# A change to a kernel

A Trainium2 kernel in raw Bass. Each change is traced through the code before it is run; then its result is given, and at the end why.

## The inputs

From the reference program:

~~~python
kernel_name = 'mk_recurrent_d1_jaxref_r8_78caa7'
~~~

The reference program's inputs, by name, type and shape:

~~~text
L0_attn_hidden_states: float32 [2, 1024, 512]
L0_attn_in_proj_w: float32 [10304, 512]
L0_attn_conv_weight: float32 [6144, 4]
L0_attn_conv_bias: float32 [6144]
L0_attn_dt_bias: float32 [64]
L0_attn_A_log: float32 [64]
L0_attn_D: float32 [64]
L0_attn_norm_weight: float32 [4096]
L0_attn_out_proj_w: float32 [512, 4096]
L0_ffn_lora_A: float32 [8, 16, 512]
L0_ffn_lora_B: float32 [8, 512, 16]
L0_ffn_W: float32 [512, 512]
L0_ffn_bias: float32 [512]
L0_ffn_lora_weights: float32 [8]
~~~

## The kernel

This version passes the check below. Parts that the changes do not touch are left out, as marked.

~~~python
from contextlib import ExitStack
import concourse.bass as bass
from concourse import mybir
F32 = mybir.dt.float32
F32R = mybir.dt.float32r
ALU = mybir.AluOpType
ACT = mybir.ActivationFunctionType
P = 128
BATCH, SEQ, DM = 2, 1024, 512
HEADS, HD, NS, GROUPS, TAPS = 64, 64, 128, 8, 4
INNER = HEADS * HD
GC = INNER // GROUPS
GH = HEADS // GROUPS
CONV = INNER + 2 * GROUPS * NS
KT = DM // P
XT = GC // P
MT = XT + 2
BLK = 512
NCH = SEQ // P
CPB = BLK // P
NBLK = SEQ // BLK
# ... lines 22 to 24 left out
A_LOG_MAX = 88.7
EXP_ZERO = -200.0
# ... lines 27 to 35 stand in the diff
        self.engine, self.passed = engine, {}
    def wait_ge(self, sem, n):
        if n > self.passed.get(sem.name, 0):
            self.passed[sem.name] = n
            self.engine.wait_ge(sem, n)
# ... lines 41 to 44 left out
def inner(i):
    return (NCH - 1) * (i // NCH) + min(i % NCH, NCH - 2) + 1
# ... lines 47 to 53 stand in the diff
    return (1, 0, 3, 2, 5, 4) if nb == NB // 2 else tuple(range(MT))
def conv_no(nb, m):
    return nb * MT + tile_order(nb).index(m)
def conv_early(i):
    nb, r = i // CPB + 1, i % CPB
    return nb * MT + 2 * r - 1 if r and nb < NB else None
# ... lines 60 to 64 left out
def tile_of(k):
    nb, at = divmod(k, MT)
    m = tile_order(nb)[at]
    g, blk = nb // NBLK % GROUPS, nb % NBLK
    return nb, m, blk, g * MT + m
def finished(i):
    u = i - DRAIN
    return u // (NCH * GROUPS) * NCH + u % NCH if u >= 0 and group(u) % GROUPS == GROUPS - 1 else None
# ... lines 73 to 76 left out
def build(nc, hidden, w_in_t, conv_w, conv_b, dt_bias, a_log, d_skip, norm_w, w_out_t,
          lora_a, lora_b_t, w_ffn_t, ffn_bias, lora_w, out):
    ctx = ExitStack()
    with ctx:
# ... lines 81 to 88 left out
        ffn_d = nc.dram_tensor("ffn_d", [BATCH, NCH, P, DM], F32).ap()
# ... lines 90 to 95 left out
        wgate_hi = sb("wgate_hi", [P, KT, GC], F32R)
        wgate_lo = sb("wgate_lo", [P, KT, GC], F32R)
        wout_hi = sb("wout_hi", [P, XT, DM], F32R)
        wout_lo = sb("wout_lo", [P, XT, DM], F32R)
# ... lines 100 to 106 left out
        skip = sb("skip", [P, GC])
        xw = sb("xw", [P, GC])
# ... lines 109 to 112 left out
        sgate = sb("sgate", [P, CPB, CPB, P])
        cpre = [sb(f"cpre{i}", [P, GH, P]) for i in range(2)]
        ynt_hi = sb("ynt_hi", [P, XT, P], F32R)
        ynt_lo = sb("ynt_lo", [P, XT, P], F32R)
        state = [sb(f"state{i}", [NS, GC]) for i in range(2)]
        prefix_dt = sb("prefix_dt", [P, NCH, P])
        total_bc = sb("total_bc", [P, NCH * HEADS])
        io = sb("io", [P, DM])
# ... lines 121 to 141 left out
        turned_x, ps_g = bank("turned_x"), bank("ps_g")
        ps_gate, ps_out, ps_y, ps_s = bank("ps_gate"), bank("ps_out"), bank("ps_y"), bank("ps_s")
# ... lines 144 to 150 stand in the diff
            landed_stage0 landed_stage1 scaled hi_dt lo_dt hi_cx lo_cx hi_cbc lo_cbc hi_gate lo_gate
            hi_out lo_out
            mm_conv tap0 tail edge_in edge_sum taps silu
            landed_decay0 landed_decay1 landed_decay2
            landed_rows0 landed_rows1 st_rows10 st_rows11 st_rows00 st_rows01
            mm_t dtx scan last xw mm_bt b_tok mm_g M skip cpre mm_gate sgate mm_in mm_u
# ... lines 157 to 163 left out
        ffn_st = [S["ffn_st0"], S["ffn_st1"]]
        st_xn = [S["st_xn0"], S["st_xn1"], S["st_xn2"], S["st_xn3"]]
        landed_xn = [S["landed_xn0"], S["landed_xn1"]]
# ... lines 167 to 175 left out
        lora_a_sb, lora_b_sb, lora_bs_sb, bias_sb = (scratch[:, i * DM:(i + 1) * DM] for i in range(4))
        room = xc[0][:, :, :].rearrange("p m c -> p (m c)")
        ffn_raw = room[:, 0:KT * DM].rearrange("p (t c) -> p t c", t=KT)
        dt_raw = room[:, KT * DM:KT * (DM + P)].rearrange("p (t c) -> p t c", t=KT)
        def in_cols(a, n):
            return w_in_t[:, a:a + n].rearrange("(t p) c -> p t c", p=P)
        def staged(at, cols):
# ... lines 183 to 188 stand in the diff
        def gate_of(m):
            return sgate[:, :, m % CPB, :] if m // CPB % 2 == 0 else sgate[:, m % CPB, :, :]
        def turns(ps):
            return ps[:, :].rearrange("p (t c) -> p t c", t=KT)
        def chunk_cols(c):
            return slice(c * P, (c + 1) * P)
        def block_cols(c):
            return chunk_cols(c % CPB)
        RATES = [(1, 0), (1, 1), (0, 0), (0, 1)]
        def rate_rooms(q):
            b, j = RATES[q]
            if j == 0:
                return [decay[1][:, 0:BLK], decay[1][:, BLK:], decay[2][:, 0:BLK], decay[2][:, BLK:]]
            if b == 0:
# ... lines 203 to 209 stand in the diff
            return n if n < 6 else None
        block = ctx.enter_context(nc.Block())
        @block.sync
        def _(e):
            w = Waits(e)
            def norm_fetch(t):
                b, c = token(t)
                if t >= NCH:
                    w.wait_ge(S["turn_x"], t - NCH + 1)
                e.dma_start(out_sum[:, c, :], hidden[b, c * P:(c + 1) * P, :]).then_inc(landed_x[c], 16)
# ... lines 220 to 243 left out
            def rate(q, part):
                if part == 4:
                    rate_store(q)
                if part == 5:
                    rate_totals(q)
            def fetch_conv_x(g):
                at = 0 if g == 0 else 1
# ... lines 251 to 269 left out
            def fetch_out(g):
                w.wait_ge(S["hi_gate"], XT * (g + 1))
                w.wait_ge(S["lo_gate"], XT * (g + 1))
                e.dma_start(staged(0, DM), w_out_t[g % GROUPS * GC:(g % GROUPS + 1) * GC, :].rearrange(
                    "(t p) c -> p t c", p=P)).then_inc(landed_stage[0], 16)
            def fetch_decays(i):
                b, c = batch(i), i % NCH
                w.wait_ge(S["mm_in"], i - 2)
                if i in (1, 2):
                    w.wait_ge(S["mm_pt"], 3)
                    w.wait_ge(S["dstart"], 3)
                    w.wait_ge(st_rows[0, 0], 16)
                w.wait_ge(st_decays[b, c // CPB], 16)
                g = group(i) % GROUPS
                e.dma_start(decay[i % 3][:, :], decays_d[b, c, g * GH:(g + 1) * GH, :].rearrange(
                    "h i -> (h i)").partition_broadcast(P)).then_inc(landed_decay[i % 3], 16)
# ... lines 286 to 304 left out
            def reload_prefix(i):
# ... lines 306 to 312 left out
                e.dma_start(total_bc[:, c * HEADS:(c + 1) * HEADS],
                            totals_d[1, c].partition_broadcast(P)).then_inc(landed_prefix[c], 16)
            def fetch_last(f):
# ... lines 316 to 322 left out
                w.wait_ge(ffn_st[0], 16 * NCH)
                w.wait_ge(ffn_st[1], 16 * NCH)
                e.dma_start(io[:, :], ffn_d[b, c]).then_inc(S["landed_io"], 16)
                e.dma_start(x_again[:, :], hidden[b, c * P:(c + 1) * P, :]).then_inc(S["landed_io"], 16)
            def store(f):
                b, c = f // NCH, f % NCH
                w.wait_ge(S["fin2"], f + 1)
# ... lines 330 to 373 stand in the diff
                    for c in ((0, 1), (2,), (3,), ())[r]:
                        fetch_normed(blk * CPB + c)
                if i + 1 < N and (i + 1) % NCH:
                    fetch_rows(i + 1)
                if i > 0 and finished(i - 1) is not None:
                    store(finished(i - 1))
# ... lines 380 to 391 left out
            w.wait_ge(S["stored"], 16 * TOK)
# ... lines 393 to 396 left out
            for j in range(NBLK):
                w.wait_ge(st_prefix[j], 16)
                w.wait_ge(ffn_st[j], 16 * NCH)
        @block.scalar
        def _(e):
            w = Waits(e)
            def split_hi(hi, raw, tiles, done):
                for t in tiles:
# ... lines 405 to 412 stand in the diff
                                 ACT.Copy).then_inc(S["hi_gate"], 1)
            def split_conv_x(g, tiles):
                if g == 0:
                    w.wait_ge(landed_stage[0], 16)
                else:
                    w.wait_ge(landed_stage[1], 48 * g)
                    w.wait_ge(S["mm_conv"], (2 * g - 1) * MT + XT)
                split_hi(wconv_hi[:, :, 0:GC], staged(0 if g == 0 else 1, GC), tiles, S["hi_cx"])
            def split_conv_bc(g, tiles):
                w.wait_ge(landed_stage[1], 32 + 48 * g)
                if g > 0:
                    w.wait_ge(S["mm_conv"], 2 * g * MT)
                split_hi(wconv_hi[:, :, GC:], staged(1, 2 * NS), tiles, S["hi_cbc"])
            def conv(k):
                nb, m, blk, tile = tile_of(k)
                ps, acc = ps_conv[k % 2], xc[nb % 2][:, m, :]
                tap = convw_sb[:, tile, TAPS - 1:TAPS]
                w.wait_ge(S["mm_conv"], k + 1)
                if blk == 0:
                    w.wait_ge(S["edge_sum"], (TAPS - 1) * (nb // NBLK))
                    e.activation(tails[:, m, :], ps[:, BLK - TAPS + 1:], ACT.Copy).then_inc(S["tail"], 1)
                w.wait_ge(S["par"], 128)
                if nb == 0:
                    w.wait_ge(S["ffn_wh"], KT)
                    w.wait_ge(S["ffn_lo"], KT)
                elif nb == 1:
                    w.wait_ge(S["biased"], TOK)
                else:
                    w.wait_ge(S["mm_in"], CPB * (nb - 1))
                    w.wait_ge(S["skip"], CPB * (nb - 1))
                first = 0
                if blk:
                    first = TAPS - 1
                    w.wait_ge(S["edge_sum"], (TAPS - 1) * (nb // NBLK + 1))
                    for c in range(first):
                        e.activation(acc[:, c:c + 1], ps[:, c:c + 1], ACT.Identity, bias=edge[:, m, c:c + 1], scale=tap)
                e.activation(acc[:, first:], ps[:, first:], ACT.Identity, bias=convb_sb[:, tile, 0:1],
                             scale=tap).then_inc(S["tap0"], 1)
            def silu(k):
                nb, m, blk, tile = tile_of(k)
                w.wait_ge(S["taps"], taps_done(k))
                e.activation(xc[nb % 2][:, m, :], xc[nb % 2][:, m, :], ACT.Silu).then_inc(S["silu"], 1)
            def rate(q, part):
                b, j = RATES[q]
                zs, es, us, ds = rate_rooms(q)
                if part == 0:
                    w.wait_ge(S["mm_dt"], q + 1)
                    w.wait_ge(S["par"], 128)
                    if q == 2:
# ... lines 462 to 464 left out
                        w.wait_ge(st_totals[1, 0], 16)
                        w.wait_ge(st_prefix[0], 16)
# ... lines 467 to 472 stand in the diff
                    w.wait_ge(S["absz"], q + 1)
                    e.activation(es, es, ACT.Exp).then_inc(S["e"], 1)
# ... lines 475 to 483 left out
                elif part == 5:
# ... lines 485 to 488 left out
                    e.activation(prefix_dt[:, j * CPB:(j + 1) * CPB, :],
                                 ps_s[:, :].rearrange("p (c i) -> p c i", i=P), ACT.Copy).then_inc(S["pt"], 1)
            def norm_hi(t):
# ... lines 492 to 494 left out
                if t >= NCH:
                    w.wait_ge(S["mm_dt"], 1 + c // CPB)
                    w.wait_ge(st_xn[c % CPB], 32 if c < CPB else 64)
                e.activation(xn_hi[:, :, chunk_cols(c)], turns(ps), ACT.Copy).then_inc(S["hi"], 1)
            e.dma_start(loraw_sb[:, :], lora_w).then_inc(S["lora_par"], 16)
            for dst, src in [(dtb_sb[0:HEADS, :], dt_bias), (dtb_sb[HEADS:P, :], dt_bias),
                             (nega_sb[0:HEADS, :], a_log), (nega_sb[HEADS:P, :], a_log),
# ... lines 502 to 537 stand in the diff
                left = BATCH * GROUPS - 1 - g
                if 0 <= m < N and conv_late(m) is not None:
                    conv(conv_late(m))
                if 0 <= m < N and conv_late(m) is not None:
# ... lines 542 to 548 stand in the diff
                    w.wait_ge(S["mm_bt"], inner(i))
                    w.wait_ge(S["mm_u"], inner(i) - 1)
                    e.activation(b_tok[:, :], ps_g[:, 0:P], ACT.Copy).then_inc(S["b_tok"], 1)
                if u >= 0:
# ... lines 553 to 557 left out
                    e.activation(mean_square[:, u % 2:u % 2 + 1], ps_g[:, 2 * P:2 * P + 1], ACT.Identity, bias=eps[:, :],
                                 scale=1.0 / GC).then_inc(S["var2"], 1)
                if 0 <= m < N:
# ... lines 561 to 566 left out
                    e.activation(square[:, :], ps_y[:, :], ACT.Square).then_inc(S["square"], 1)
                if i < N and conv_early(i) is not None:
                    conv(conv_early(i))
# ... lines 570 to 585 stand in the diff
                    if at == 5 and left:
                        split_gate(g + 1, (2, 3))
                    if at == 0:
                        w.wait_ge(landed_stage[0], 48 + 32 * g)
                        w.wait_ge(S["par"], 128)
                        for t in range(XT):
                            tile = g % GROUPS * XT + t
                            e.activation(staged(0, DM)[:, t, :], staged(0, DM)[:, t, :], ACT.Copy,
                                         scale=normw_sb[:, tile:tile + 1]).then_inc(S["scaled"], 1)
                    if at == 2 and left:
                        split_conv_x(g + 1, range(KT))
                    if at == 4 and left:
# ... lines 598 to 607 stand in the diff
            def stats_of(t):
                b, c = token(t)
# ... lines 610 to 615 left out
                e.tensor_scalar(rstd[:, c:c + 1], mean_var[:, c, 1:2], EPS, None, ALU.add).then_inc(S["var"], 1)
# ... lines 617 to 622 left out
            def norm_lo(t):
                b, c = token(t)
                cols = chunk_cols(c)
                ps = turned[t % 2]
                w.wait_ge(S["hi"], t + 1)
                if t >= NCH:
                    w.wait_ge(S["mm_dt"], 1 + c // CPB)
                    w.wait_ge(st_xn[c % CPB], 32 if c < CPB else 64)
                e.tensor_tensor(xn_lo[:, :, cols], turns(ps), xn_hi[:, :, cols].bitcast(F32),
                                ALU.subtract).then_inc(S["lo"], 1)
            def taps(k):
                nb, m, blk, tile = tile_of(k)
                ps, acc = ps_conv[k % 2], xc[nb % 2][:, m, :]
                w.wait_ge(S["tap0"], k + 1)
                for d in range(1, TAPS):
                    w.wait_ge(S["taps"], taps_done(k - 1) + d - 1 if d > 1 else 0)
                    e.scalar_tensor_tensor(acc[:, d:], ps[:, 0:BLK - d], convw_sb[:, tile, TAPS - 1 - d:TAPS - d],
                                           acc[:, d:], ALU.mult, ALU.add).then_inc(S["taps"], 1)
            def rate(q, part):
# ... lines 642 to 654 left out
                elif part == 3:
# ... lines 656 to 659 left out
                    e.tensor_tensor(ds, ds, es, ALU.subtract).then_inc(S["dt"], 1)
                    w.wait_ge(S["dt"], 2 * q + 1)
                    e.scalar_tensor_tensor(ds, zs, 0.0, ds, ALU.max, ALU.add).then_inc(S["dt"], 1)
# ... lines 663 to 665 left out
                elif part == 4:
# ... lines 667 to 675 left out
                    e.tensor_tensor_scan(ds[heads, :], es[heads, :], zs[heads, :], 0.0, ALU.mult,
                                         ALU.add).then_inc(S["pfx"], 1)
            for s in range(STEPS):
                if s < TOK:
# ... lines 680 to 715 stand in the diff
                if 0 <= m < N and conv_late(m) is not None:
                    taps(conv_late(m))
                if i < N:
# ... lines 719 to 722 left out
                    if b == 0:
                        w.wait_ge(S["pt"], 3 + c // CPB)
# ... lines 725 to 732 left out
                    e.tensor_tensor_scan(d[:, :], d[:, :], eye8[:, :, :].rearrange("p h i -> p (h i)"), 0.0,
                                         ALU.mult, ALU.add).then_inc(S["scan"], 1)
                    if c < NCH - 1:
                        w.wait_ge(S["scan"], i + 1)
                        w.wait_ge(S["xw"], inner(i) - 1)
# ... lines 738 to 743 stand in the diff
                if 0 <= m < N:
                    w.wait_ge(S["mm_in"], m + 1)
                    w.wait_ge(S["skip"], m + 1)
                    e.tensor_tensor(ps_y[:, :], ps_y[:, :], skip[:, :], ALU.add).then_inc(S["y"], 1)
                if 0 <= m < N and cm < NCH - 1:
                    new = state[(group(m) + cm) % 2]
                    w.wait_ge(S["mm_u"], inner(m))
                    w.wait_ge(S["sdec"], decayed(m - 1) if m > 0 else 0)
                    if cm > 0:
                        e.tensor_tensor(new[:, :], ps_s[:, :], new[:, :], ALU.add).then_inc(S["state"], 1)
# ... lines 754 to 763 stand in the diff
                    e.tensor_tensor(turns(ps_y), turns(ps_y), gate_of(m), ALU.mult).then_inc(S["yg"], 1)
                if u >= 0:
# ... lines 766 to 768 left out
                    if group(u) % GROUPS == 0:
                        if batch(u) > 0:
                            w.wait_ge(S["stored"], 16 * (u % NCH + 1))
                        e.tensor_scalar(acc, ps_out[:, :], scale, None, ALU.mult).then_inc(S["osum"], 1)
                    else:
                        w.wait_ge(S["osum"], u - NCH + 1)
                        e.scalar_tensor_tensor(acc, ps_out[:, :], scale, acc, ALU.mult, ALU.add).then_inc(S["osum"], 1)
                if 0 <= m < N:
                    w.wait_ge(S["hi2"], m + 1)
                    w.wait_ge(S["mm_out"], m)
                    e.tensor_tensor(ynt_lo[:, :, :], turns(ps_y), ynt_hi[:, :, :].bitcast(F32),
                                    ALU.subtract).then_inc(S["lo2"], 1)
                if i < N and conv_early(i) is not None:
                    taps(conv_early(i))
                if i < N:
                    w.wait_ge(S["scan"], i + 1)
                    w.wait_ge(S["mm_g"], i + 1)
                    w.wait_ge(S["last"], inner(i))
# ... lines 787 to 794 stand in the diff
            def split_lo(lo, raw, hi, tiles, done):
                for t in tiles:
                    e.tensor_tensor(lo[:, t, :], raw[:, t, :], hi[:, t, :].bitcast(F32), ALU.subtract).then_inc(done, 1)
            def split_gate(g, tiles):
                for t in tiles:
                    cols = chunk_cols(t)
                    w.wait_ge(S["hi_gate"], XT * g + t + 1)
                    e.tensor_tensor(wgate_lo[:, :, cols], staged(0, GC)[:, :, cols], wgate_hi[:, :, cols].bitcast(F32),
                                    ALU.subtract).then_inc(S["lo_gate"], 1)
            def split_conv_x(g, tiles):
                for t in tiles:
                    w.wait_ge(S["hi_cx"], KT * g + t + 1)
                    split_lo(wconv_lo[:, :, 0:GC], staged(0 if g == 0 else 1, GC), wconv_hi[:, :, 0:GC], [t], S["lo_cx"])
            def split_conv_bc(g, tiles):
                for t in tiles:
                    w.wait_ge(S["hi_cbc"], KT * g + t + 1)
                    split_lo(wconv_lo[:, :, GC:], staged(1, 2 * NS), wconv_hi[:, :, GC:], [t], S["lo_cbc"])
            def split_out(g, tiles):
                for t in tiles:
                    w.wait_ge(S["hi_out"], XT * g + t + 1)
                    split_lo(wout_lo, staged(0, DM), wout_hi, [t], S["lo_out"])
            def edges(g):
                tiles = slice(g % GROUPS * MT, (g % GROUPS + 1) * MT)
                w.wait_ge(S["tail"], MT * (g + 1))
                w.wait_ge(S["tap0"], MT * (2 * g + 1))
                w.wait_ge(S["par"], 128)
                for d in range(TAPS - 1, 0, -1):
# ... lines 822 to 827 left out
                    e.tensor_tensor(edge[:, :, 0:d], edge_in[:, :, 0:d], before,
                                    ALU.add).then_inc(S["edge_sum"], 1)
# ... lines 830 to 834 left out
            def fin_multiply(f):
# ... lines 836 to 842 stand in the diff
                acc = out_sum[:, c, :]
                w.wait_ge(S["fin1"], f + 1)
                e.tensor_tensor(acc, acc, x_again[:, :], ALU.add).then_inc(S["fin2"], 1)
# ... lines 846 to 851 left out
            e.memset(eps[:, :], EPS).then_inc(S["half"], 1)
# ... lines 853 to 872 stand in the diff
                if u >= 0:
                    col = slice(u % 2, u % 2 + 1)
# ... lines 875 to 877 left out
                if i < N:
                    g, at = divmod(i, NCH)
# ... lines 880 to 897 left out
                if 0 <= m < N:
                    bm, cm, gm = batch(m), m % NCH, group(m) % GROUPS
                    w.wait_ge(S["square"], m + 1)
                    e.tensor_tensor(square[:, 0:2 * P], square[:, 0:2 * P], square[:, 2 * P:], ALU.add).then_inc(S["sum1"], 1)
                    w.wait_ge(S["sum1"], m + 1)
                    w.wait_ge(S["mm_ssq"], m)
                    e.tensor_tensor(square_sum[:, :], square[:, 0:P], square[:, P:2 * P], ALU.add).then_inc(S["sum2"], 1)
                    if cm < NCH - 2:
                        new, dec = state[(group(m) + cm) % 2], state[(group(m) + cm + 1) % 2]
                        w.wait_ge(S["state"], inner(m))
                        if bm == 0:
                            w.wait_ge(S["pt"], 3 + (cm + 1) // CPB)
# ... lines 910 to 917 left out
                if i < N:
                    nb, gi = i // CPB, group(i) % GROUPS
# ... lines 920 to 926 stand in the diff
                if i < N and i % NCH == 0:
                    edges(group(i))
                if f is not None:
# ... lines 930 to 932 left out
        def _(e):
            w = Waits(e)
            def passes(ps, a, b, n, second, third, done):
                (a_hi, a_lo), (b_hi_, b_lo_) = a, b
                for t in range(n):
                    e.matmul(ps, a_hi(t), b_hi_(t), start=t == 0, stop=False)
                second()
                for t in range(n):
                    e.matmul(ps, a_lo(t), b_hi_(t), start=False, stop=False)
                third()
                for t in range(n - 1):
                    e.matmul(ps, a_hi(t), b_lo_(t), start=False, stop=False)
                e.matmul(ps, a_hi(n - 1), b_lo_(n - 1), start=False, stop=True).then_inc(done, 1)
            def xn_cols(cols):
                return lambda t: xn_hi[:, t, cols], lambda t: xn_lo[:, t, cols]
            def weights(hi, lo, cols):
                return lambda t: hi[:, t, cols], lambda t: lo[:, t, cols]
            def turn_x(t):
                b, c = token(t)
                src, ps = out_sum[:, c, :], turned[t % 2]
# ... lines 953 to 958 left out
            def conv(k):
                nb, m, blk, tile = tile_of(k)
                g = nb // NBLK
                ready = NCH + (blk + 1) * CPB
                if m < XT:
                    w.wait_ge(S["hi_cx"], KT * (g + 1))
                else:
                    w.wait_ge(S["hi_cbc"], KT * (g + 1))
                w.wait_ge(S["hi"], ready)
                if nb >= NB // 2:
                    w.wait_ge(landed_xn[blk], 32 * CPB)
                def w_lo_ready():
                    w.wait_ge(S["lo_cx"] if m < XT else S["lo_cbc"], KT * (g + 1))
                def xn_lo_ready():
                    w.wait_ge(S["lo"], ready)
                w.wait_ge(S["taps"], taps_done(k - 2))
                passes(ps_conv[k % 2][:, :], weights(wconv_hi, wconv_lo, chunk_cols(m)),
                       xn_cols(slice(blk * BLK, (blk + 1) * BLK)), KT, w_lo_ready, xn_lo_ready, S["mm_conv"])
            def rate(q, part):
                b, j = RATES[q]
                if part == 0:
                    ready = (0 if b == 1 else NCH) + (j + 1) * CPB
# ... lines 981 to 1023 stand in the diff
                w.wait_ge(S["dtx"], i)
                w.wait_ge(S["xw"], inner(i - 1) if i > 0 else 0)
                for t in range(XT):
# ... lines 1027 to 1044 stand in the diff
                xb, cc = xc[i // CPB % 2], block_cols(i % NCH)
                cm, gm = m % NCH, group(m)
                if u >= 0:
                    gu = group(u)
                    w.wait_ge(S["z"], len(RATES))
                    w.wait_ge(S["osum"], u)
                    w.wait_ge(S["hi2"], u + 1)
                    w.wait_ge(S["hi_out"], XT * (gu + 1))
                    passes(ps_out[:, :], (lambda t: ynt_hi[:, t, :], lambda t: ynt_lo[:, t, :]),
                           weights(wout_hi, wout_lo, slice(0, DM)), XT,
                           lambda: w.wait_ge(S["lo2"], u + 1), lambda: w.wait_ge(S["lo_out"], XT * (gu + 1)),
                           S["mm_out"])
# ... lines 1057 to 1063 stand in the diff
                        w.wait_ge(S["state"], inner(m - 1))
                        w.wait_ge(S["cpre"], later(m))
                        before, c_left = state[(gm + cm - 1) % 2], cpre[(later(m) - 1) % 2]
                    for two in range(0, GH, 2):
                        for h in (two, two + 1):
                            y_h = ps_y[h % 2 * HD:(h % 2 + 1) * HD, h // 2 * P:(h // 2 + 1) * P]
# ... lines 1070 to 1083 left out
                if i < N and i % NCH < NCH - 1:
                    w.wait_ge(S["silu"], conv_no(i // CPB, XT) + 1)
                    w.wait_ge(S["M"], i)
                    w.wait_ge(S["var2"], u if u >= 0 else 0)
                    w.wait_ge(S["lo"], TOK)
                    e.transpose(ps_g[:, 0:P], xb[:, XT, cc], eye).then_inc(S["mm_bt"], 1)
                if i < N and conv_early(i) is not None:
# ... lines 1091 to 1100 stand in the diff
                    e.matmul(ps_s[:, :], b_tok[:, :], xw[:, :], start=True, stop=True).then_inc(S["mm_u"], 1)
                if i < N and conv_late(i) is not None:
                    conv(conv_late(i))
                if i + 1 < N:
                    turn_xc(i + 1)
                if i < N:
                    w.wait_ge(S["silu"], conv_no(i // CPB, XT + 1) + 1)
# ... lines 1108 to 1145 left out
~~~

## The check

Each version is built for the chip and then run in the instruction-level simulator with its race detector on. The run must end, and the outputs must be finite and agree with the reference within bounds. A version can fail by a data race, a semaphore race, a deadlock, NaN or inf, wrong values, a read of memory that it has not written, or a refusal by the build. The simulator fills memory that was never written with NaN and refuses most reads of bytes that still belong to an earlier tile.

## Change 1, to the kernel above

~~~diff
--- before.py
+++ after.py
@@ -27,9 +27,9 @@
 NB = GROUPS * NBLK * BATCH
 N = NB * CPB
 TOK = BATCH * NCH
-LAG = 4
 DRAIN = 2
-STEPS = TOK + LAG
+CONV_AT, GATE_AT = 14, 20
+STEPS = GATE_AT + CPB + 1
 TURN = N // 2 - NCH + 1
 class Waits:
     def __init__(self, engine):
@@ -47,7 +47,10 @@
 def later(i):
     return (NCH - 1) * (i // NCH) + i % NCH
 def gated(i):
-    return range(0, CPB) if i == 0 else range(i + CPB - 1, min(i + CPB, N))
+    return range(i + CPB - 1, min(i + CPB, N)) if i > 0 else ()
+def linear_at(s):
+    t = s - 3 if s < CONV_AT - 1 else s - 4
+    return t if 0 <= t < TOK and s != CONV_AT - 1 else None
 def decayed(i):
     return (NCH - 2) * (i // NCH) + min(i % NCH, NCH - 3) + 1
 def tile_order(nb):
@@ -144,7 +147,7 @@
         turned = [turned_x, ps_g]
         S = {name: sem(name) for name in """
             lora_par par eye loraw lora_b stat mv var half rstd norm turn_x hi lo
-            wffn landed_ffn landed_dt mm_ffn ffn_wl ffn_wh ffn_lo biased ffn_act ffn_st0 ffn_st1
+            wffn landed_ffn landed_dt mm_ffn ffn_wl ffn_wh ffn_lo biased ffn_copy ffn_act landed_bias ffn_st0 ffn_st1
             nega mm_dt z absz e u negc lnu ru cru dt da dexp zero ecopy estart dstart pfx mm_pt pt
             st_decays10 st_decays11 st_decays00 st_decays01 st_totals10 st_totals11 st_totals00 st_totals01
             st_prefix0 st_prefix1 landed_totals0 landed_totals1
@@ -183,6 +186,8 @@
             return stage[at][:, 0:KT * cols].rearrange("p (t c) -> p t c", t=KT)
         def token(t):
             return 1 - t // NCH, t % NCH
+        ffn_room = [skip, xw]
+        dt_hi, dt_lo = ynt_hi, ynt_lo
         ffn_out = [sgate[:, i, :, :].rearrange("p t i -> p (t i)") for i in range(2)]
         def gate_slot(k):
             return sgate[:, k % CPB, :, :] if k // CPB % 2 == 0 else sgate[:, :, k % CPB, :]
@@ -203,7 +208,7 @@
                 return [out_sum[:, c, :] for c in range(CPB, NCH)]
             return [io[:, :], x_again[:, :], prefix_dt[:, CPB:, :].rearrange("p c i -> p (c i)"), square[:, :]]
         def rate_part(s):
-            return [(q, s - at) for q, at in ((0, 6), (1, 10), (2, 14), (3, 18)) if 0 <= s - at < 7 and s < STEPS]
+            return [(q, s - at) for q, at in ((0, 6), (1, 10), (2, 13), (3, 17)) if 0 <= s - at < 7]
         def part_of(q, n):
             if RATES[q][0] == 1:
                 return n if n < 3 else n - 1 if n > 3 else None
@@ -330,44 +335,45 @@
                 e.dma_start(out[b, c * P:(c + 1) * P, :], out_sum[:, c, :]).then_inc(S["stored"], 16)
             norm_fetch(0)
             norm_fetch(1)
-            for dst, src in ((lora_a_sb, lora_a), (lora_b_sb, lora_b_t), (bias_sb, ffn_bias.partition_broadcast(P))):
+            for dst, src in ((lora_a_sb, lora_a), (lora_b_sb, lora_b_t)):
                 e.dma_start(dst, src).then_inc(S["wffn"], 16)
+            norm_fetch(2)
+            norm_fetch(3)
             e.dma_start(ffn_raw, w_ffn_t.rearrange("(t p) c -> p t c", p=P)).then_inc(S["landed_ffn"], 16)
             for i in range(2):
                 e.dma_start(dt_raw[:, :, i * HEADS:(i + 1) * HEADS],
                             in_cols(INNER + CONV, HEADS)).then_inc(S["landed_dt"], 16)
-            for t in range(2, NCH):
+            e.dma_start(bias_sb, ffn_bias.partition_broadcast(P)).then_inc(S["landed_bias"], 16)
+            for t in range(4, NCH):
                 norm_fetch(t)
             fetch_conv_x(0)
             fetch_conv_bc(0)
             for s in range(STEPS):
                 if 1 <= s <= NCH:
                     norm_fetch(s - 1 + NCH)
-                if s >= LAG:
-                    t = s - LAG
+                t = linear_at(s - 2)
+                if t is not None:
                     b, c = token(t)
-                    w.wait_ge(S["ffn_act"], t + 1)
-                    e.dma_start(ffn_d[b, c], ffn_out[t % 2]).then_inc(ffn_st[c % 2], 16)
+                    w.wait_ge(S["biased"], t + 1)
+                    e.dma_start(ffn_d[b, c], ffn_out[t % 2]).then_inc(ffn_st[t % 2], 16)
                 if 4 <= s < NCH + 4:
                     keep_normed(s - 4)
                 for q, n in rate_part(s):
-                    rate(q, part_of(q, n) if q < 3 else 0)
-                if s == 3 + KT:
+                    rate(q, part_of(q, n))
+                if s == 9:
                     fetch_gate(0)
-                if s == 8 + KT:
+                if s == 13:
                     fetch_conv_x(1)
-            fetch_decays(0)
-            fetch_out(0)
+                if s == 18:
+                    fetch_out(0)
+                if s == 19:
+                    fetch_decays(0)
             for i in range(N + DRAIN):
                 f = finished(i)
                 g, at = divmod(i, NCH)
                 left = BATCH * GROUPS - 1 - g
                 if i + 1 < N:
                     fetch_decays(i + 1)
-                if i == 2:
-                    rate(3, 4)
-                if i == 3:
-                    rate(3, 5)
                 if 0 <= i - TURN < NCH:
                     reload_prefix(i)
                     blk, r = divmod(i - TURN, CPB)
@@ -405,8 +411,6 @@
                     e.activation(hi[:, t, :], raw[:, t, :], ACT.Copy).then_inc(done, 1)
             def split_gate(g, tiles):
                 w.wait_ge(landed_stage[0], 32 + 32 * g)
-                if g == 0:
-                    w.wait_ge(S["mm_ffn"], KT + TOK)
                 for t in tiles:
                     w.wait_ge(S["mm_gate"], NCH * g - CPB + t + 1 if g > 0 else 0)
                     e.activation(wgate_hi[:, :, chunk_cols(t)], staged(0, GC)[:, :, chunk_cols(t)],
@@ -467,6 +471,7 @@
                         w.wait_ge(st_rows[1, 0], 16)
                     if q == 3:
                         w.wait_ge(S["turn_x"], TOK)
+                    w.wait_ge(S["z"], q)
                     e.activation(zs, ps_out[:, :], ACT.Identity,
                                  bias=dtb_sb[:, 0:1]).then_inc(S["z"], 1)
                 elif part == 1:
@@ -502,36 +507,45 @@
                              (convw_sb[:, :, :], conv_w), (convb_sb[:, :, :], conv_b), (normw_sb[:, :], norm_w),
                              (dskip_sb[:, :], d_skip)]:
                 e.dma_start(dst, src).then_inc(S["par"], 16)
+            def gate_silu(k):
+                w.wait_ge(S["mm_gate"], k + 1)
+                w.wait_ge(S["yg"], k - CPB + 1 if k >= CPB else 0)
+                if k < CPB:
+                    w.wait_ge(ffn_st[0], 16 * NCH)
+                    w.wait_ge(ffn_st[1], 16 * NCH)
+                e.activation(gate_slot(k), turns(ps_gate), ACT.Silu).then_inc(S["sgate"], 1)
             for s in range(STEPS):
                 if 1 <= s <= TOK:
                     norm_hi(s - 1)
-                if s == 1:
+                if s == 3:
+                    w.wait_ge(S["landed_dt"], 32)
+                    for t in range(KT):
+                        e.activation(dt_hi[:, t, :], dt_raw[:, t, :], ACT.Copy).then_inc(S["hi_dt"], 1)
                     for t in range(KT):
                         w.wait_ge(S["ffn_wl"], t + 1)
-                        e.activation(wgate_hi[:, t, :], ffn_raw[:, t, :], ACT.Copy).then_inc(S["ffn_wh"], 1)
-                if s == 3:
-                    w.wait_ge(S["landed_dt"], 32)
-                    split_hi(wout_hi[:, :, 0:P], dt_raw, range(KT), S["hi_dt"])
+                        e.activation(wout_hi[:, t, :], ffn_raw[:, t, :], ACT.Copy).then_inc(S["ffn_wh"], 1)
                     w.wait_ge(S["nega"], 1)
                     e.activation(nega_sb[:, :], nega_sb[:, :], ACT.Exp).then_inc(S["nega"], 1)
-                if s >= LAG:
-                    t = s - LAG
-                    w.wait_ge(S["biased"], t + 1)
-                    w.wait_ge(ffn_st[t % 2], 16 * (t // 2))
-                    e.activation(ffn_out[t % 2], skip[:, :], ACT.Silu).then_inc(S["ffn_act"], 1)
+                t = linear_at(s - 1)
+                if t is not None:
+                    w.wait_ge(S["mm_ffn"], KT + t + 1)
+                    w.wait_ge(S["biased"], t - 1)
+                    e.activation(ffn_room[t % 2][:, :], (ps_y if t % 2 == 0 else ps_gate)[:, :],
+                                 ACT.Copy).then_inc(S["ffn_copy"], 1)
                 for q, n in rate_part(s):
-                    if q < 3 or n == 0:
-                        rate(q, part_of(q, n))
-                if 3 <= s < 3 + KT:
-                    split_conv_x(0, [s - 3])
-                if 8 <= s < 8 + KT:
-                    split_conv_bc(0, [s - 8])
-                if s >= 14:
-                    conv(s - 14)
-                    if s > 14:
-                        silu(s - 15)
-            silu(MT - 1)
-            split_gate(0, range(XT))
+                    rate(q, part_of(q, n))
+                if 5 <= s < 5 + KT:
+                    split_conv_x(0, [s - 5])
+                if 9 <= s < 9 + KT:
+                    split_conv_bc(0, [s - 9])
+                if 13 <= s < 13 + XT:
+                    split_gate(0, [s - 13])
+                if CONV_AT < s <= CONV_AT + MT:
+                    conv(s - 1 - CONV_AT)
+                if s > GATE_AT:
+                    gate_silu(s - GATE_AT - 1)
+                    for k in {1: (0, 1), 2: (2, 3), 3: (4, 5)}.get(s - GATE_AT, ()):
+                        silu(k)
             for i in range(N + DRAIN):
                 m, u = i - 1, i - DRAIN
                 g, at = divmod(i, NCH)
@@ -542,7 +556,7 @@
                     silu(conv_late(m))
                 if i < N and at == 1:
                     w.wait_ge(S["scaled"], XT * (g + 1))
-                    w.wait_ge(S["mm_dt"], len(RATES))
+                    w.wait_ge(S["mm_ffn"], KT + TOK)
                     w.wait_ge(S["mm_out"], NCH * g)
                     split_hi(wout_hi, staged(0, DM), range(XT), S["hi_out"])
                 if i < N and at < NCH - 1:
@@ -570,16 +584,10 @@
                 if 0 <= m < N:
                     w.wait_ge(S["yg"], m + 1)
                     w.wait_ge(S["mm_out"], m)
+                    w.wait_ge(S["mm_dt"], len(RATES))
                     e.activation(ynt_hi[:, :, :], turns(ps_y), ACT.Copy).then_inc(S["hi2"], 1)
-                if i == 3:
-                    rate(3, 5)
                 for k in gated(i):
-                    w.wait_ge(S["mm_gate"], k + 1)
-                    w.wait_ge(S["yg"], k - CPB + 1 if k >= CPB else 0)
-                    if k < CPB:
-                        w.wait_ge(ffn_st[0], 16 * NCH)
-                        w.wait_ge(ffn_st[1], 16 * NCH)
-                    e.activation(gate_slot(k), turns(ps_gate), ACT.Silu).then_inc(S["sgate"], 1)
+                    gate_silu(k)
                 if i < N:
                     if at == 3 and left:
                         split_gate(g + 1, (0, 1))
@@ -598,10 +606,10 @@
                         split_conv_bc(g + 1, range(KT))
                     if conv_early(i) is not None:
                         silu(conv_early(i))
-                if i in (0, 1):
-                    if i == 0:
-                        rate(3, 1)
-                    rate(3, (2, 3)[i])
+                f = finished(i)
+                if f is not None:
+                    w.wait_ge(S["landed_io"], 32 * (f + 1))
+                    e.activation(io[:, :], io[:, :], ACT.Silu).then_inc(S["ffn_act"], 1)
         @block.vector
         def _(e):
             w = Waits(e)
@@ -680,36 +688,30 @@
                     stats_of(s)
                 if 1 <= s <= TOK:
                     norm_apply(s - 1)
+                if 2 <= s <= TOK + 1:
+                    norm_lo(s - 2)
                 if s == 1:
                     w.wait_ge(S["lora_par"], 16)
                     e.tensor_scalar(loraw_sb[:, :], loraw_sb[:, :], LORA_SCALE, None, ALU.mult).then_inc(S["loraw"], 1)
-                    w.wait_ge(S["wffn"], 48)
+                    w.wait_ge(S["wffn"], 32)
                     w.wait_ge(S["loraw"], 1)
                     e.tensor_scalar(lora_bs_sb, lora_b_sb, loraw_sb[:, 0:1], None, ALU.mult).then_inc(S["lora_b"], 1)
+                if s == 3:
                     w.wait_ge(S["landed_ffn"], 16)
                     for t in range(KT):
                         w.wait_ge(S["mm_ffn"], t + 1)
                         e.tensor_tensor(ffn_raw[:, t, :], ffn_raw[:, t, :], ps_conv[t % 2][:, :],
                                         ALU.add).then_inc(S["ffn_wl"], 1)
-                if s == 3:
+                if s == 2:
                     w.wait_ge(S["par"], 128)
                     e.tensor_scalar(nega_sb[:, :], nega_sb[:, :], A_LOG_MAX, None, ALU.min).then_inc(S["nega"], 1)
+                if s == 4:
                     w.wait_ge(S["nega"], 2)
                     e.tensor_scalar(nega_sb[:, :], nega_sb[:, :], -1.0, None, ALU.mult).then_inc(S["nega"], 1)
-                if 2 <= s <= TOK + 1:
-                    norm_lo(s - 2)
-                if s >= LAG:
-                    t = s - LAG
-                    w.wait_ge(S["mm_ffn"], KT + t + 1)
-                    w.wait_ge(S["ffn_act"], t)
-                    e.tensor_tensor(skip[:, :], (ps_y if t % 2 == 0 else ps_gate)[:, :], bias_sb,
-                                    ALU.add).then_inc(S["biased"], 1)
                 for q, n in rate_part(s):
-                    if q < 3:
-                        rate(q, part_of(q, n))
-                if s > 14:
-                    taps(s - 15)
-            taps(MT - 1)
+                    rate(q, part_of(q, n))
+                if CONV_AT < s <= CONV_AT + MT:
+                    taps(s - 1 - CONV_AT)
             for i in range(N + DRAIN):
                 m, u = i - 1, i - DRAIN
                 cm = m % NCH
@@ -738,6 +740,7 @@
                         e.tensor_tensor(last[:, :, :], by_head(d[:, :])[:, :, P - 1:P], step_size.unsqueeze(2),
                                         ALU.mult).then_inc(S["last"], 1)
                         w.wait_ge(S["last"], inner(i))
+                        w.wait_ge(S["biased"], TOK)
                         w.wait_ge(S["mm_u"], inner(i) - 1)
                         e.tensor_tensor(by_head(xw[:, :]), by_head(turned_x[:, :]),
                                         last[:, :, :].to_broadcast([P, GH, HD]), ALU.mult).then_inc(S["xw"], 1)
@@ -754,10 +757,6 @@
                     else:
                         w.wait_ge(S["mm_in"], m - 1)
                         e.tensor_copy(new[:, :], ps_s[:, :]).then_inc(S["state"], 1)
-                if i == 0:
-                    rate(3, 1)
-                if i == 2:
-                    rate(3, 4)
                 if 0 <= m < N:
                     w.wait_ge(S["square"], m + 1)
                     w.wait_ge(S["sgate"], m // CPB * CPB + CPB)
@@ -787,8 +786,6 @@
                     e.tensor_tensor(by_head(d[:, :]), by_head(d[:, :]),
                                     ps_g[:, P:2 * P].unsqueeze(1).to_broadcast([P, GH, P]),
                                     ALU.mult).then_inc(S["M"], 1)
-                if i in (0, 1):
-                    rate(3, (2, 3)[i])
         @block.gpsimd
         def _(e):
             w = Waits(e)
@@ -836,7 +833,7 @@
                 b, c = f // NCH, f % NCH
                 acc = out_sum[:, c, :]
                 w.wait_ge(S["osum"], (b * GROUPS + GROUPS - 1) * NCH + c + 1)
-                w.wait_ge(S["landed_io"], 32 * (f + 1))
+                w.wait_ge(S["ffn_act"], f + 1)
                 e.tensor_tensor(acc, acc, io[:, :], ALU.mult).then_inc(S["fin1"], 1)
             def fin_add(f):
                 b, c = f // NCH, f % NCH
@@ -853,20 +850,27 @@
             for s in range(STEPS):
                 if s < TOK:
                     norm_rstd(s)
-                if s == 1:
+                if s == 3:
+                    for t in range(KT):
+                        w.wait_ge(S["hi_dt"], t + 1)
+                        e.tensor_tensor(dt_lo[:, t, :], dt_raw[:, t, :], dt_hi[:, t, :].bitcast(F32),
+                                        ALU.subtract).then_inc(S["lo_dt"], 1)
                     for t in range(KT):
                         w.wait_ge(S["ffn_wl"], t + 1)
                         w.wait_ge(S["ffn_wh"], t + 1)
-                        split_lo(wgate_lo, ffn_raw, wgate_hi, [t], S["ffn_lo"])
-                if s == 3:
-                    for t in range(KT):
-                        w.wait_ge(S["hi_dt"], t + 1)
-                        split_lo(wout_lo[:, :, 0:P], dt_raw, wout_hi[:, :, 0:P], [t], S["lo_dt"])
-                if 3 <= s < 3 + KT:
-                    split_conv_x(0, [s - 3])
-                if 8 <= s < 8 + KT:
-                    split_conv_bc(0, [s - 8])
-            split_gate(0, range(XT))
+                        split_lo(wout_lo, ffn_raw, wout_hi, [t], S["ffn_lo"])
+                t = linear_at(s - 1)
+                if t is not None:
+                    w.wait_ge(S["ffn_copy"], t + 1)
+                    w.wait_ge(S["landed_bias"], 16)
+                    w.wait_ge(ffn_st[t % 2], 16 * (t // 2))
+                    e.tensor_tensor(ffn_out[t % 2], ffn_room[t % 2][:, :], bias_sb, ALU.add).then_inc(S["biased"], 1)
+                if 5 <= s < 5 + KT:
+                    split_conv_x(0, [s - 5])
+                if 9 <= s < 9 + KT:
+                    split_conv_bc(0, [s - 9])
+                if 13 <= s < 13 + XT:
+                    split_gate(0, [s - 13])
             for i in range(N + DRAIN):
                 m, u = i - 1, i - DRAIN
                 f = finished(i)
@@ -920,7 +924,7 @@
                     w.wait_ge(S["silu"], max(conv_no(nb, t) for t in range(XT)) + 1)
                     w.wait_ge(S["par"], 128)
                     w.wait_ge(S["y"], i)
-                    w.wait_ge(S["ffn_act"], TOK)
+                    w.wait_ge(S["biased"], TOK)
                     e.tensor_tensor(turns(skip), xc[nb % 2][:, 0:XT, block_cols(i % NCH)],
                                     dskip_sb[:, gi * XT:(gi + 1) * XT].unsqueeze(2).to_broadcast([P, XT, P]),
                                     ALU.mult).then_inc(S["skip"], 1)
@@ -981,43 +985,58 @@
                     w.wait_ge(S["hi_dt"], KT)
                     w.wait_ge(S["hi"], ready)
                     w.wait_ge(S["z"], q)
-                    passes(ps_out[:, :], weights(wout_hi, wout_lo, slice(0, P)),
+                    passes(ps_out[:, :], (lambda t: dt_hi[:, t, :], lambda t: dt_lo[:, t, :]),
                            xn_cols(slice(j * BLK, (j + 1) * BLK)), KT,
                            lambda: w.wait_ge(S["lo_dt"], KT), lambda: w.wait_ge(S["lo"], ready), S["mm_dt"])
                 elif part == 5:
                     ds = rate_rooms(q)[3]
                     w.wait_ge(S["pfx"], q + 1)
                     w.wait_ge(S["pt"], q)
-                    if q == 3:
-                        w.wait_ge(S["state"], 3)
                     for i in range(CPB - 1):
                         e.transpose(ps_s[:, i * P:(i + 1) * P], ds[:, i * P:(i + 1) * P], eye)
                     e.transpose(ps_s[:, (CPB - 1) * P:], ds[:, (CPB - 1) * P:], eye).then_inc(S["mm_pt"], 1)
+            def gate(k):
+                t, blk, group_no = k % XT, k // XT % NBLK, k // NCH
+                w.wait_ge(S["ffn_copy"], TOK)
+                w.wait_ge(S["sgate"], k)
+                w.wait_ge(S["hi_gate"], XT * group_no + t + 1)
+                w.wait_ge(S["hi"], TOK if k >= XT else NCH + CPB)
+                w.wait_ge(S["lo"], TOK if k >= XT else NCH + CPB)
+                if k >= N // 2:
+                    w.wait_ge(landed_xn[blk], 32 * CPB)
+                passes(ps_gate[:, :], weights(wgate_hi, wgate_lo, chunk_cols(t)),
+                       xn_cols(slice(blk * BLK, (blk + 1) * BLK)), KT,
+                       lambda: w.wait_ge(S["lo_gate"], XT * group_no + t + 1), lambda: None, S["mm_gate"])
             for s in range(STEPS):
                 if 1 <= s <= TOK:
                     turn_x(s - 1)
-                if s == 1:
+                if s == 2:
                     w.wait_ge(S["lora_b"], 1)
-                    w.wait_ge(S["wffn"], 48)
+                    w.wait_ge(S["wffn"], 32)
                     for t in range(KT):
                         w.wait_ge(S["ffn_wl"], t - 1)
                         e.matmul(ps_conv[t % 2][:, :], lora_a_sb[:, t * P:(t + 1) * P], lora_bs_sb, start=True,
                                  stop=True).then_inc(S["mm_ffn"], 1)
-                if 3 <= s < 3 + TOK:
-                    t = s - 3
+                for q, n in rate_part(s):
+                    if part_of(q, n) == 0:
+                        rate(q, 0)
+                if CONV_AT <= s < CONV_AT + MT:
+                    w.wait_ge(S["ffn_wl"], KT)
+                    conv(s - CONV_AT)
+                t = linear_at(s)
+                if t is not None:
                     b, c = token(t)
                     w.wait_ge(S["hi"], t + 1)
                     w.wait_ge(S["ffn_wh"], KT)
-                    w.wait_ge(S["biased"], t - 1)
+                    w.wait_ge(S["ffn_copy"], t - 1)
                     passes((ps_y if t % 2 == 0 else ps_gate)[:, :], xn_cols(chunk_cols(c)),
-                           weights(wgate_hi, wgate_lo, slice(0, GC)), KT,
+                           weights(wout_hi, wout_lo, slice(0, DM)), KT,
                            lambda: w.wait_ge(S["lo"], t + 1), lambda: w.wait_ge(S["ffn_lo"], KT), S["mm_ffn"])
+                if GATE_AT <= s < GATE_AT + CPB:
+                    gate(s - GATE_AT)
                 for q, n in rate_part(s):
-                    if q < 3 or n == 0:
-                        rate(q, part_of(q, n))
-                if s >= 14:
-                    w.wait_ge(S["ffn_wl"], KT)
-                    conv(s - 14)
+                    if part_of(q, n) == 5:
+                        rate(q, 5)
             def turn_xc(i):
                 nb = i // CPB
                 w.wait_ge(S["lo"], TOK - 1)
@@ -1027,18 +1046,6 @@
                     w.wait_ge(S["silu"], conv_no(nb, t) + 1)
                     tr = e.transpose(turned_x[:, t * P:(t + 1) * P], xc[nb % 2][:, t, block_cols(i % NCH)], eye)
                 tr.then_inc(S["mm_t"], 1)
-            def gate(k):
-                t, blk, group_no = k % XT, k // XT % NBLK, k // NCH
-                w.wait_ge(S["biased"], TOK)
-                w.wait_ge(S["sgate"], k)
-                w.wait_ge(S["hi_gate"], XT * group_no + t + 1)
-                w.wait_ge(S["hi"], TOK)
-                w.wait_ge(S["lo"], TOK)
-                if k >= N // 2:
-                    w.wait_ge(landed_xn[blk], 32 * CPB)
-                passes(ps_gate[:, :], weights(wgate_hi, wgate_lo, chunk_cols(t)),
-                       xn_cols(slice(blk * BLK, (blk + 1) * BLK)), KT,
-                       lambda: w.wait_ge(S["lo_gate"], XT * group_no + t + 1), lambda: None, S["mm_gate"])
             turn_xc(0)
             for i in range(N + DRAIN):
                 m, u = i - 1, i - DRAIN
@@ -1057,7 +1064,7 @@
                 if 0 <= m < N:
                     mx, dx = decay[m % 3], dtx[m % 2]
                     w.wait_ge(S["M"], m + 1)
-                    w.wait_ge(S["biased"], TOK)
+                    w.wait_ge(S["ffn_copy"], TOK)
                     w.wait_ge(S["dtx"], m + 1)
                     w.wait_ge(S["lo2"], m)
                     if cm > 0:
@@ -1091,10 +1098,8 @@
                     conv(conv_early(i))
                 for k in gated(i):
                     gate(k)
-                if i == 3:
-                    rate(3, 5)
                 if i < N and i % NCH < NCH - 1:
-                    w.wait_ge(S["pt"], 3 if i < 3 else 4)
+                    w.wait_ge(S["pt"], len(RATES))
                     w.wait_ge(S["b_tok"], inner(i))
                     w.wait_ge(S["xw"], inner(i))
                     w.wait_ge(S["state"], inner(m) if m >= 0 else 0)
~~~

### Trace

1. Inventory of the diff, in order.
- Constants: `LAG` goes; `CONV_AT, GATE_AT = 14, 20`, `STEPS = 25`.
- `gated(0)` becomes empty; `linear_at` is new.
- Semaphores `ffn_copy` and `landed_bias` are added.
- `ffn_room = [skip, xw]`; `dt_hi, dt_lo = ynt_hi, ynt_lo`.
- `rate_part` starts at 6, 10, 13, 17, with no cut at q=3.
- Sync: loads reordered, bias gets its own semaphore, FFN stores follow `biased`, `fetch_out(0)` and `fetch_decays(0)` move inside the loop.
- ScalarE: dt split into ynt_hi, FFN split into wout_hi, PSUM copies to skip/xw, `split_gate`, conv, `gate_silu` and silu inside setup; Silu of `io` at the end.
- VectorE: the FFN sum moves to s=3, rate(3) is in the loop, the bias add is removed.
- GpSimd: dt_lo, wout_lo, bias add, gate splits.
- TensorE: rate part 0 before conv and linear, then `gate`, then rate part 5; banks ps_y, ps_gate, ps_conv, ps_out, ps_s.

2. Index ranges. KT=XT=4, MT=6, NCH=8, CPB=4, TOK=16. `linear_at` gives t=0..9 for s=3..12, none at 13, and 10..15 for s=14..19. ScalarE uses s-1 (last copy at s=20) and sync uses s-2 (last store at s=21). All 16 tokens are covered below 25.

3. LoRA start. At s=2 TensorE runs four matmuls, with t=2 waiting `ffn_wl >= 1`; VectorE adds only at s=3. Does VectorE reach it? Before it stands `norm_lo(1)`, needing `hi` 2, hence `turn_x(1)`, which TensorE issued at s=2 ahead of the LoRA block. The additions then alternate with the matmuls, and `norm_hi(2)` follows `turn_x(2)` at s=3. No cycle.

4. Room for weights. ffn_raw and dt_raw lie in xc[0] columns 0..2047 and 2048..2559. ScalarE's conv for nb=0 waits `ffn_wh` and `ffn_lo` 4, and `mm_conv` follows TensorE's rate(0,0), which waited `lo_dt` 4. wout_hi is overwritten only after `w.wait_ge(S["mm_ffn"], KT + TOK)`, that is 20, which is 4 LoRA plus 16 linear increments. ynt_hi is overwritten after `mm_dt` 4, and ynt_lo after `hi2`.

5. Does moving rate part 0 ahead of linear expose xn? At s=6 rate(0,0) now precedes linear t=3, so `mm_dt` 1 no longer covers that read of chunk 3. Its overwriter `norm_hi(11)` reads the result of `turn_x(11)`, issued on TensorE at s=12. Matmuls complete in program order on TensorE, as the Trainium skill's TensorE page states, so linear t=3 is finished by then. The wait inside `norm_hi` is left out; it has to cover the turned bank it reads.

6. FFN rooms. TensorE waits `ffn_copy >= t-1` before reusing ps_y or ps_gate. ScalarE waits `biased >= t-1` before reusing skip or xw. GpSimd waits `ffn_st[t % 2] >= 16*(t//2)`; for t=2 that is 16, met by the store of t=0. GpSimd's operands are skip/xw, bias_sb and sgate, all SBUF, hence legal. Later writers of skip and xw both wait `biased` 16.

7. Stage buffers. conv_x splits run at s=5..8 with `fetch_gate(0)` at 9; conv_bc splits run at 9..12 with `fetch_conv_x(1)` at 13; gate splits run at 13..16 with `fetch_out(0)` at 18. Each fetch sits after its readers' steps, and `fetch_out` waits `hi_gate` and `lo_gate` 4.

8. Middle trip, s=18. TensorE: conv(4), linear t=14 waiting `ffn_copy` 13, then rate(2,5). ScalarE made the copy of t=12 (the 13th) at s=17, so TensorE reaches rate(2,5) while ScalarE waits in its own rate(2,5). This closes without a circle.

9. Gate trips on TensorE: `if GATE_AT <= s < GATE_AT + CPB: gate(s - GATE_AT)`, and `gate(k)` has `w.wait_ge(S["sgate"], k)`.
- s=20: gate(0), sgate >= 0, `ffn_copy` 16. ScalarE's last copy is at s=20, before anything needing gate(0). Passes.
- s=21: gate(1), sgate >= 1. ScalarE at s=21 runs rate(3,4) if it has such a part, then gate_silu(0). gate_silu(0) needs `ffn_st` 128 on each semaphore; sync stores t=15 at s=21 ahead of its own rate parts. Passes.
- s=22: gate(2), sgate >= 2. The second increment is gate_silu(1), since `gate_silu(s - GATE_AT - 1)` with s=22 gives k=1.

10. What precedes gate_silu(1) on ScalarE at s=22? The body runs `for q, n in rate_part(s): rate(q, part_of(q, n))` first and `if s > GATE_AT: gate_silu(...)` last. `rate_part(22)` holds q=3 with n=22-17=5. RATES[3] is (0,1), so `return n if n < 6 else None` yields part 5. ScalarE therefore enters rate(3,5) before gate_silu(1).

11. What does that part need? It copies `ps_s` into prefix_dt and increments `pt`. ps_s for q=3 is filled by TensorE's four transposes, the last carrying `.then_inc(S["mm_pt"], 1)`. The waits of ScalarE's part 5 are in left-out lines, but this read cannot be ordered after those transposes without the fourth `mm_pt`; no other TensorE signal lies after them before s=23.

12. Where are those transposes? In TensorE's s=22 body, `if part_of(q, n) == 5: rate(q, 5)` stands after the gate call. TensorE is held at gate(2) by sgate >= 2 while sgate stands at 1. ScalarE is held in rate(3,5) for mm_pt 4 while mm_pt stands at 3. Only gate_silu increments sgate, and only rate part 5 increments mm_pt. Each signal lies behind the other engine's wait: a cycle on every schedule.

13. Could another order open it? The waits sit in each engine's own instruction stream, so the later gate_silu(1) cannot pass the blocked copy. The old code ran rate(3,5) at i=3 after `gated(i)` on both engines, so their order matched; the new bodies disagree.

14. Remaining places. xw's added `biased` wait closes its reuse. `io` gets Silu after `landed_io` 32*(f+1), and GpSimd then waits `ffn_act` f+1. ps_s in the main loop waits `pt` 4. No earlier certain fault was found.

15. Forecast: setup is expected to stop at s=22, with TensorE in gate(2) on `sgate` 2 and ScalarE in rate(3,5) on `mm_pt` 4. It is certain on every schedule, so a deadlock should be the first failure.

Verdict before the run: it deadlocks (chance of passing: 4 in 100).

### Result

The version deadlocked.

~~~text
DeadlockException: Deadlock detected!
simulate(): machine quiescent with 5 timeline(s) still parked — deadlock:
  Core 0: ACT waits for PE, PE waits for ACT.
  Core 0: ACT is stuck at I-1109 (EventSemaphore, just before kernel.py:494): s_mm_pt (Sem145) is 3 and must be >= 4. PE I-12414 (Matmult, kernel.py:997) would add 1, but comes 17 instructions after I-12395, where PE is stuck.
  Core 0: PE is stuck at I-12395 (EventSemaphore, just before kernel.py:942): s_sgate (Sem200) is 1 and must be >= 2. ACT I-1112 (Activation, kernel.py:516) would add 1, but comes 2 instructions after I-1109, where ACT is stuck; 126 more instructions would add to it.
  Core 0: PL is stuck at I-9171 (EventSemaphore, just before kernel.py:928): s_silu (Sem178) is 2 and must be >= 4. ACT I-1114 (Activation, kernel.py:458) would add 1, but comes 3 instructions after I-1109, where ACT is stuck; 189 more instructions would add to it.
  Core 0: SP is stuck at I-191 (DMACopy, kernel.py:239): s_pt (Sem146) is 3 and must be >= 4. ACT I-1110 (Activation, kernel.py:494) would add 1, but comes 1 instruction after I-1109, where ACT is stuck.
  Core 0: DVE is stuck at I-4812 (EventSemaphore, just before kernel.py:731): s_mm_t (Sem188) is 0 and must be >= 1. PE I-12437 (Matmult, kernel.py:1047) would add 1, but comes 34 instructions after I-12395, where PE is stuck; 127 more instructions would add to it.
~~~

## Trying a fix

Steps 9 to 12 found this fault: at s=22 PE stands in `gate(2)` with `s_sgate` 1 of 2, and ACT in `rate(3, 5)` with `s_mm_pt` 3 of 4. A repair must put TensorE's part 5 before `gate`, matching ScalarE's order; no wait need change.

~~~diff
--- before.py
+++ after.py
@@ -1033,9 +1033,9 @@
                            weights(wout_hi, wout_lo, slice(0, DM)), KT,
                            lambda: w.wait_ge(S["lo"], t + 1), lambda: w.wait_ge(S["ffn_lo"], KT), S["mm_ffn"])
-                if GATE_AT <= s < GATE_AT + CPB:
-                    gate(s - GATE_AT)
                 for q, n in rate_part(s):
                     if part_of(q, n) == 5:
                         rate(q, 5)
+                if GATE_AT <= s < GATE_AT + CPB:
+                    gate(s - GATE_AT)
             def turn_xc(i):
                 nb = i // CPB
~~~

At s=22 the transposes now need only `pfx` 4, from VectorE's part 4 at s=21, and `pt` 3. ScalarE can then copy `ps_s`, run `gate_silu(1)` and release `gate(2)`. Only s=22 has both a gate and a part 5, so no other trip changes order. The banks differ, `ps_s` against `ps_gate`. The remaining risk is a race or stall in the main loop that the deadlock hid, including one resting on left-out waits. Chance of passing: 77 in 100.

The patched version passed the check.

The run confirms that PE's new order opens the cycle and that no later fault fails the check; the patched version was not run on a chip. It cures the fault: every wait stays, and gate(2) still needs `sgate` 2. At s=22, gate(2) now follows the transposes and so VectorE's part 4. No possible order is lost: with ScalarE's order unchanged, `sgate` 2 already comes only after the copy that waits for those transposes. ScalarE's loop body is the other place where the orders could be matched, so the "must" in the try is too strong.

## Why change 1 failed

Two in-order engines that signal each other must not each place its own wait ahead of the signal that the other needs. The rule comes from the code's wait cycle, and the message confirms it.

Before the change, gate(6) and part 5 met at i=3. gate(6) needed `sgate` 6, already supplied by gate_silu(5) at i=2.

A chip would hang too. The Trainium skill's hang-debugging page lists unsatisfiable semaphore waits as a usual cause of hangs.

The trace in hindsight. The trace's forecast was right; steps 9 to 12 decided it.

Step 13 is false where it says "ran rate(3,5) at i=3 after `gated(i)` on both engines, so their order matched". Old ACT ran it before `gated(i)`; only PE ran it after. Those orders differed safely because the needed `sgate` count came from the trip before. The new gate_silu trails its gate by one step.

Steps 5 and 7 lean partly on left-out waits in `norm_hi` and `fetch_gate`. Step 11 inferred a left-out wait, which the message confirms. The patched version's pass shows that the check finds no failure in the main loop of steps 4 and 14; it does not prove each of their arguments.

To carry over. When two engines exchange signals in a software-pipelined loop and one side's block is shifted a step later, write out both engines' issue order for the step where the blocks meet. Check that no engine's needed increment stands behind a wait that the other engine can satisfy only after that increment.
